# A change to a kernel

A Trainium2 kernel in raw Bass. Each change is traced through the code before it is run; then its result is given, and at the end why.

## The inputs

From the reference program:

~~~python
kernel_name = 'mk_macaron_d1_jaxref_r8_3406a5'
~~~

The reference program's inputs, by name, type and shape:

~~~text
L0_attn_x: float32 [4, 512, 128]
L0_attn_Wq: float32 [128, 1024]
L0_attn_Wk: float32 [128, 1024]
L0_attn_Wv: float32 [128, 1024]
L0_attn_Wo: float32 [1024, 128]
L0_ffn_router_w: float32 [128, 8]
L0_ffn_w1: float32 [8, 128, 128]
L0_ffn_w2: float32 [8, 128, 128]
L0_ffn_shared_gate_up: float32 [128, 256]
L0_ffn_shared_down: float32 [128, 128]
L0_ffn_shared_gate_w: float32 [128, 1]
~~~

## The kernel

This version passes the check below. Parts that the changes do not touch are left out, as marked.

~~~python
import concourse.bass as bass
from concourse import mybir
from contextlib import ExitStack
def macaron_kernel(nc, x_in, wq_in, wk_in, wv_in, wo_in, router_in, w1_in, w2_in, gate_up_in,
                   down_in, shared_gate_in, out):
    fp32 = mybir.dt.float32
    fp32r = mybir.dt.float32r
    int32 = mybir.dt.int32
    ALU = mybir.AluOpType
    ACT = mybir.ActivationFunctionType
    AX = mybir.AxisListType
    ds = bass.ds
    B, S, D = x_in.shape
    E, _, F = w1_in.shape
    HD = 64
    H = wq_in.shape[1] // HD
    BLK = 64
    P = 128
    QT = S // P
    NBLK = S // BLK
    PAIRS = H // 2
    UNITS = B * H
    NE = E + 1
    NH = NE + 1
    EPS = 1e-5
    RSQRT_SEED = float(0x5F3759DF)
    FAR = -3.0e38
    TINY = 2.0 ** -60
    TILES = B * QT
    CR = HD + 2 * NBLK
    ctx = ExitStack()
    with ctx:
        def sb(name, shape, dt=fp32):
            return ctx.enter_context(nc.sbuf_tensor(name, shape, dt))
        def sem(name):
            return ctx.enter_context(nc.semaphore(name))
# ... lines 37 to 39 left out
        w1_hi = sb("w1_hi", [D, NH * F], fp32r)
        w1_lo = sb("w1_lo", [D, NH * F], fp32r)
        w2 = sb("w2", [F, NE * D])
        router_hi = sb("router_hi", [D, P], fp32r)
        router_lo = sb("router_lo", [D, P], fp32r)
        wqkv = sb("wqkv", [D, 3, H * HD])
        wo = sb("wo", [2 * HD, PAIRS * D])
        oT = sb("oT", [2 * HD, B * PAIRS * S])
        w_raw = oT[:, 0:NH * F]
        router_raw = oT[:, 2048:2048 + P]
        sel_raw = oT[:, 4096:4096 + NE * P]
        block_raw = oT[HD:CR, 8192:8192 + S]
        xs_hi = sb("xs_hi", [D, S], fp32r)
        xs_lo = sb("xs_lo", [D, S], fp32r)
# ... lines 54 to 56 left out
        NU = 4
# ... lines 58 to 63 left out
        half = sb("half", [P, 2, 2 * NBLK, BLK // 2])
        pT = sb("pT", [P, QT, S])
        hid = e_sb[:, :, :].rearrange("p g (n s) -> p (g n) s", n=2)
        hc = pT
        logitT = pT[0:NE, :, :].rearrange("e b s -> e (b s)")
        xn = half[:, :, :, :].rearrange("p a b c -> p a (b c)")
        comb = xn[:, 0, :].rearrange("p (t e) -> p t e", e=32)
        rt = qk_pair[:, :, :].rearrange("p a (b c) -> p (a b) c", c=TILES * 16)
        ident = sb("ident", [P, P])
        sel = sb("sel", [P, NE * P], fp32r)
        combT = sb("combT", [P, B * S], fp32r)
        stats = sb("stats", [P, TILES, 6])
        rs = sb("rs", [P, 4, TILES])
        ones8 = sb("ones8", [P, TILES * E])
        reset0 = sb("reset0", [P, TILES * NBLK])
        reset1 = sb("reset1", [P, QT * NBLK])
        far0 = sb("far0", [P, QT * NBLK])
# ... lines 81 to 84 left out
        ctile = sb("ctile", [P, QT, CR])
        psA = ctx.enter_context(nc.psum_tensor("psA", [P, 4, S], fp32))
        psB = [ctx.enter_context(nc.psum_tensor(f"psB{n}", [P, S], fp32)) for n in range(2)]
        psY = ctx.enter_context(nc.psum_tensor("psY", [P, S], fp32))
        psM = ctx.enter_context(nc.psum_tensor("psM", [P, S], fp32))
        cb_banks = (psB[0], psB[1], psM)
        x_in_s = [sem(f"x_in_s{b}") for b in range(B)]; w_in_s = sem("w_in_s"); wa_in_s = sem("wa_in_s")
        r_zero_s = sem("r_zero_s"); r_in_s = sem("r_in_s")
        consts_s = sem("consts_s"); pool_step = sem("pool_step"); split_s = sem("split_s")
        dve_step = sem("dve_step")
        xn_s = sem("xn_s"); xT_ps = sem("xT_ps"); xT_hi_s = sem("xT_hi_s"); xT_lo_s = sem("xT_lo_s")
        logit_ps = sem("logit_ps"); logitT_s = sem("logitT_s"); lt_ps = sem("lt_ps")
        rexp_in = sem("rexp_in"); rexp_s = sem("rexp_s")
        comb_s = sem("comb_s"); combT_ps = sem("combT_ps"); combT_s = sem("combT_s")
        hid_ps = sem("hid_ps"); silu_s = sem("silu_s"); up_s = sem("up_s")
        cb_ps = sem("cb_ps"); hc_s = sem("hc_s"); y_ps = sem("y_ps"); x_s = sem("x_s")
        xs_s = sem("xs_s"); wqk_s = sem("wqk_s"); wv_s = sem("wv_s")
        q_ps = sem("q_ps"); q_hi_s = sem("q_hi_s"); q_lo_s = sem("q_lo_s")
        k_ps = sem("k_ps"); k_hi_s = sem("k_hi_s"); k_lo_s = sem("k_lo_s")
        v_ps = sem("v_ps"); v_s = sem("v_s"); qk0_s = sem("qk0_s"); qk1_s = sem("qk1_s")
# ... lines 105 to 111 left out
        QK_DMAS = 6
        FFN_LAG = 2
        def raw(ap):
            return ap.bitcast(fp32)
        def past(eng, semaphore, count):
            if not isinstance(count, int) or count > 0:
                eng.wait_ge(semaphore, count)
        TURNS = UNITS // NU
        def in_slots(eng, slot):
            for i in (-1, 0):
                for s in range(NU):
                    slot(i, s)
            with eng.Fori(1, TURNS - 1) as i:
                for s in range(NU):
                    slot(i, s)
            for s in range(NU):
                slot(TURNS - 1, s)
        def unit(i, k):
            return i * NU + k
        def pair(i, k):
            return i * (NU // 2) + k // 2
        def is_unit(u):
            return not isinstance(u, int) or 0 <= u < UNITS
        def is_pair(p):
            return not isinstance(p, int) or 0 <= p < UNITS // 2
        @block.sync
        def _(sp):
# ... lines 139 to 142 left out
            for n, w in enumerate((wq_in, wk_in, wv_in)):
                sp.dma_start(wqkv[:, n, :], w).then_inc(wa_in_s, 16)
            sp.dma_start(wo[:, :].rearrange("r (h d) -> r h d", d=D),
                         wo_in.rearrange("(h r) d -> r h d", r=2 * HD)).then_inc(wa_in_s, 16)
            def head_copies(n, h, p, done):
                rows = slice(h * HD, (h + 1) * HD)
                for to in range(2):
                    sp.dma_start(raw(q_hh[n][to * HD:(to + 1) * HD, :]), qk_pair[rows, 0, :])\
                      .then_inc(done, 16)
                sp.dma_start(raw(q_lc[n][0:HD, :]), qk_pair[rows, 1, :]).then_inc(done, 16)
                sp.dma_start(raw(k_hl[n][0:HD, :]), qk_pair[rows, 2, :]).then_inc(done, 16)
                sp.dma_start(raw(k_hb[n][0:HD, :]), qk_pair[rows, 2, :]).then_inc(done, 16)
                sp.dma_start(raw(k_hl[n][HD:2 * HD, :]), qk_pair[rows, 3, :]).then_inc(done, 16)
            def load_xs(b):
                sp.wait_ge(xT_hi_s, B + 1 + b)
                sp.wait_ge(xT_lo_s, B + 1 + b)
                sp.dma_start(raw(xs_hi[:, :]), raw(xT_hi[:, ds(b * S, S)])).then_inc(xs_s, 16)
                sp.dma_start(raw(xs_lo[:, :]), raw(xT_lo[:, ds(b * S, S)])).then_inc(xs_s, 16)
            def slot(i, s):
                u, p = unit(i, s), pair(i, s + NU)
                if is_pair(p):
                    if s % 2 == 0:
                        sp.wait_ge(k_lo_s, p + 1)
                    else:
                        past(sp, sT_ps, QT * (u + 1))
                    head_copies(s, s % 2, p, (qk0_s, qk1_s)[s % 2])
                if s == 2 and is_pair(pair(i, s + 2)) and not (isinstance(i, int) and i < 0):
                    sp.wait_ge(v_ps, pair(i, s + 2))
                    load_xs(unit(i, s + 2) // H)
            load_xs(0)
            in_slots(sp, slot)
            for b in range(B):
                sp.wait_ge(x_s, B + b + 1)
                sp.dma_start(out[b].rearrange("(t p) d -> p t d", p=P),
                             xv[:, b * QT:(b + 1) * QT, :]).then_inc(out_s, 16)
            sp.wait_ge(out_s, 16 * B)
        @block.gpsimd
        def _(pool):
            steps = [0]
            def step(ins):
                steps[0] += 1
                ins.then_inc(pool_step, 1)
                pool.wait_ge(pool_step, steps[0])
            pool.memset(router_raw, 0.0).then_inc(r_zero_s, 1)
            pool.wait_ge(r_zero_s, 1)
            for tile, value in ((ident[:, :], 0.0), (sel_raw, 0.0), (reset0[:, :], 1.0),
                                (reset1[:, :], 1.0), (ones8[:, :], 1.0), (far0[:, :], 0.0),
                                (raw(combT[:, :]), 0.0), (ctile[:, :, :], 0.0), (block_raw, 0.0)):
                step(pool.memset(tile, value))
            step(pool.affine_select(out=ident[:, :], in_=ident[:, :], compare_op=ALU.not_equal, fill=1.0,
                                    base=0, pattern=[[-1, P]], channel_multiplier=1))
            selv = sel_raw[0:2 * NE, :].rearrange("r (e f) -> r e f", f=P)
            for twin in range(2):
                step(pool.affine_select(out=selv, in_=selv, compare_op=ALU.not_equal, fill=1.0,
                                        base=twin * NE, pattern=[[1, NE], [0, P]],
                                        channel_multiplier=-1))
            blv = block_raw.rearrange("r (j k) -> r j k", k=BLK)
            for twin in range(2):
                step(pool.affine_select(out=blv, in_=blv, compare_op=ALU.not_equal, fill=1.0,
                                        base=twin * NBLK, pattern=[[1, NBLK], [0, BLK]],
                                        channel_multiplier=-1))
            for tile, at, value in ((reset0, 0, 0.0), (reset1, NBLK - 1, 0.0), (far0, 0, FAR)):
                tv = tile[:, :].rearrange("p (t j) -> p t j", j=NBLK)
                step(pool.memset(tv[:, :, at:at + 1], value))
            pool.tensor_copy(sel[:, :], sel_raw).then_inc(consts_s, 1)
            pool.wait_ge(consts_s, 1)
            for n in range(NU):
                pool.tensor_copy(k_hb[n][HD:CR, :], block_raw).then_inc(consts_s, 1)
                pool.wait_ge(consts_s, n + 2)
            def split_hi(p, which, used, done):
                past(pool, used, p)
                src = wqkv[:, which, ds((p % PAIRS) * P, P)]
                pool.tensor_copy(w_hi[:, which, :], src).then_inc(done, 1)
                pool.wait_ge(done, 2 * p + 1)
                return src
            def split_lo(src, which, done):
                pool.tensor_tensor(w_lo[:, which, :], src, raw(w_hi[:, which, :]), ALU.subtract)\
                    .then_inc(done, 1)
            QK, VV = slice(0, 2), slice(2, 3)
            def slot(i, s):
                n = unit(i, s + 2)
                if s % 2 == 1:
                    which, used, done, p = QK, k_ps, wqk_s, pair(i, s + 5)
                else:
                    which, used, done, p = VV, v_ps, wv_s, pair(i, s + 2)
                if is_pair(p):
                    src = split_hi(p, which, used, done)
                for g in range(2):
                    if is_unit(n):
                        pool.wait_ge(e_s, 2 * n + g + 1)
                        past(pool, bsum_s, 2 * n + g - 1)
                        ev = e_sb[:, g, :].rearrange("p (j k) -> p j k", k=BLK)
                        pool.tensor_tensor(half[:, g, :, :], ev[:, :, 0:BLK // 2],
                                           ev[:, :, BLK // 2:BLK], ALU.add).then_inc(half_s, 1)
                    if g == 0 and is_pair(p):
                        split_lo(src, which, done)
            pool.wait_ge(wa_in_s, 16 * 4)
            src = split_hi(0, QK, k_ps, wqk_s)
            split_lo(src, QK, wqk_s)
            in_slots(pool, slot)
        @block.scalar
        def _(act):
            act.wait_ge(r_zero_s, 1)
            act.dma_start(router_raw[:, 0:E], router_in).then_inc(r_in_s, 16)
            act.dma_start(router_raw[:, E:NE], shared_gate_in).then_inc(r_in_s, 16)
            act.dma_start(w_raw[:, 0:E * F].rearrange("d (e f) -> d e f", f=F),
                          w1_in.rearrange("e d f -> d e f")).then_inc(w_in_s, 16)
            act.dma_start(w_raw[:, E * F:NH * F], gate_up_in).then_inc(w_in_s, 16)
            act.dma_start(w2[:, 0:E * D].rearrange("f (e d) -> f e d", d=D),
                          w2_in.rearrange("e f d -> f e d")).then_inc(w_in_s, 16)
            act.dma_start(w2[:, E * D:NE * D], down_in).then_inc(w_in_s, 16)
            def turned(norm):
                for b in range(B):
                    act.wait_ge(xT_ps, B * norm + b + 1)
                    nc.scalar.activation(xT_hi[:, b * S:(b + 1) * S], psA[:, b, :], ACT.Copy)\
                        .then_inc(xT_hi_s, 1)
            def ffn(phase):
                turned(2 * phase)
                for b in range(B):
                    act.wait_ge(logit_ps, B * phase + b + 1)
                    nc.scalar.activation(logitT[:, b * S:(b + 1) * S], psB[b % 2][0:NE, :], ACT.Copy)\
                        .then_inc(logitT_s, 1)
                act.wait_ge(rexp_in, phase + 1)
                lv = rt[:, 1, :].rearrange("p (t e) -> p t e", e=16)
                nc.scalar.activation(lv[:, :, 0:E], lv[:, :, 0:E], ACT.Exp).then_inc(rexp_s, 1)
                nc.scalar.activation(lv[:, :, E:NE], lv[:, :, E:NE], ACT.Tanh, scale=0.5)\
                    .then_inc(rexp_s, 1)
                def silu(b, e):
                    g = b + B * phase
                    act.wait_ge(hid_ps, NH * g + e + 1)
                    past(act, hc_s, NE * g + e - 2)
                    nc.scalar.activation(hid[:, e % 3, :], psA[:, e % 4, :], ACT.Silu)\
                        .then_inc(silu_s, 1)
                def experts(b, first):
                    for e in range(NE):
                        silu(b, e)
                        if first and e == 0:
                            for k in range(B):
                                act.wait_ge(combT_ps, B * phase + k + 1)
                                nc.scalar.activation(combT[0:2 * NE, k * S:(k + 1) * S],
                                                     (psM, psY)[k % 2][0:2 * NE, :], ACT.Copy)\
                                    .then_inc(combT_s, 1)
                experts(0, True)
                with act.Fori(1, B) as b:
                    experts(b, False)
            act.wait_ge(w_in_s, 16 * 4)
            act.wait_ge(r_in_s, 32)
            nc.scalar.activation(router_hi[:, :], router_raw, ACT.Copy).then_inc(split_s, 1)
            nc.scalar.activation(w1_hi[:, :], w_raw, ACT.Copy).then_inc(split_s, 1)
            ffn(0)
            turned(1)
# ... lines 294 to 299 left out
            def slot(i, s):
                u, m, n = unit(i, s), unit(i, s + 1), unit(i, s + 2)
                def exps(g):
                    if is_unit(n):
                        act.wait_ge(nm_s, 2 * n + g + 1)
                        past(act, half_s, 2 * n + g - 1)
                        for q in (2 * g, 2 * g + 1):
                            ins = nc.scalar.activation(e_sb[:, g, (q % 2) * S:(q % 2 + 1) * S],
                                                       psA[:, q, :], ACT.Exp,
                                                       bias=nm[:, s % 2, q:q + 1])
                        ins.then_inc(e_s, 1)
                def weighted(k):
                    if is_unit(u):
                        act.wait_ge(sT_ps, QT * u + k + 1)
                        nc.scalar.activation(pT[:, k, :], psB[k % 2][:, :], ACT.Exp).then_inc(pT_s, 1)
                weighted(0)
                weighted(1)
                if is_unit(unit(i, s - 1)):
                    output(unit(i, s - 1), s - 1)
                p, pv = pair(i, s + 4), pair(i, s + 1)
                qk = s % 2 == 0 and is_pair(p)
                if qk:
                    act.wait_ge(q_ps, p + 1)
                    past(act, qk0_s, 16 * QK_DMAS * p)
                    past(act, qk1_s, 16 * QK_DMAS * p)
                    nc.scalar.activation(qk_pair[:, 0, :].bitcast(fp32r), psM[:, :], ACT.Copy,
                                         scale=HD ** -0.5).then_inc(q_hi_s, 1)
                if s % 2 == 1 and is_pair(pv):
                    act.wait_ge(v_ps, pv + 1)
                    nc.scalar.activation(v_st[(s // 2 + 1) % 2][:, :, :].rearrange("p t d -> p (t d)"),
                                         psM[:, :], ACT.Copy).then_inc(v_s, 1)
                exps(0)
                if is_unit(m):
                    act.wait_ge(ln_in, m + 1)
                    nc.scalar.activation(st[:, 2, :], st[:, 2, :], ACT.Ln).then_inc(ln_s, 1)
                weighted(2)
                weighted(3)
                exps(1)
                if is_unit(m):
                    act.wait_ge(cT_ps, m + 1)
                    nc.scalar.activation(q_lc[(s + 1) % NU][HD:CR, :], psA[HD:CR, 0, :], ACT.Copy)\
                        .then_inc(cT_s, 1)
                if qk:
                    act.wait_ge(k_ps, p + 1)
                    nc.scalar.activation(qk_pair[:, 2, :].bitcast(fp32r), psM[:, :], ACT.Copy)\
                        .then_inc(k_hi_s, 1)
            in_slots(act, slot)
            output(UNITS - 1, UNITS - 1)
            for b in range(B):
                act.wait_ge(zT_ps, b + 1)
                nc.scalar.activation(pT[:, b, :], psA[:, b, :], ACT.Copy).then_inc(zT_s, 1)
            ffn(1)
        @block.vector
        def _(dve):
            V = nc.vector
            base, at, turn = [0], [0], [None, 0]
            def post(ins):
                at[0] += 1
                ins.then_inc(dve_step, 1)
                return at[0]
            def need(mark):
                dve.wait_ge(dve_step, base[0] + mark if turn[0] is None
                            else turn[0] * turn[1] + (base[0] + mark))
            def step(ins):
                need(post(ins))
            def norm(phase, ready):
                for b in range(B):
                    ready(b)
                    for t in range(QT * b, QT * (b + 1)):
                        ins = V.bn_stats(stats[:, t, :], x[:, t * D:(t + 1) * D])
                step(ins)
                me, qe, mo, qo = (stats[:, :, k] for k in (1, 2, 4, 5))
                mean, var, y, a = (rs[:, k, :] for k in range(4))
                V.tensor_tensor(a, me, mo, ALU.subtract)
                V.tensor_tensor(mean, me, mo, ALU.add)
                step(V.tensor_tensor(var, qe, qo, ALU.add))
                V.scalar_tensor_tensor(a, a, 0.25, a, ALU.mult, ALU.mult)
                V.tensor_scalar(mean, mean, 0.5, None, ALU.mult)
                step(V.tensor_scalar(var, var, 1.0 / D, EPS, ALU.mult, ALU.add))
                step(V.tensor_tensor(var, var, a, ALU.add))
                step(V.tensor_scalar(y.bitcast(int32), var.bitcast(int32), -0.5, RSQRT_SEED,
                                     ALU.mult, ALU.add))
                for _ in range(3):
                    step(V.scalar_tensor_tensor(a, y, -0.5, var, ALU.mult, ALU.mult))
                    step(V.tensor_tensor(a, a, y, ALU.mult))
                    step(V.scalar_tensor_tensor(y, a, 1.5, y, ALU.add, ALU.mult))
                def lo(b):
                    dve.wait_ge(xT_hi_s, B * phase + b + 1)
                    V.tensor_tensor(xT_lo[:, b * S:(b + 1) * S], psA[:, b, :],
                                    raw(xT_hi[:, b * S:(b + 1) * S]), ALU.subtract)\
                     .then_inc(xT_lo_s, 1)
                for b in range(B):
                    if b >= 2:
                        dve.wait_ge(xT_ps, B * phase + b - 1)
                    for t in range(QT):
                        k = QT * b + t
                        ins = V.tensor_scalar(xn[:, b % 2, t * D:(t + 1) * D], x[:, k * D:(k + 1) * D],
                                              mean[:, k:k + 1], y[:, k:k + 1], ALU.subtract, ALU.mult)
                    ins.then_inc(xn_s, 1)
                    if b >= 1:
                        lo(b - 1)
                lo(B - 1)
            def router(phase):
                logit, ls, m, pc, sel1, sel2, w = (rt[:, n, :].rearrange("p (t e) -> p t e", e=16)
                                                   for n in range(7))
                flat = rt[:, 7, :]
                mask_f, count_f = flat[:, 0:TILES * E], flat[:, TILES * E:2 * TILES * E]
                mask = mask_f.rearrange("p (t e) -> p t e", e=E)
                count = count_f.rearrange("p (t e) -> p t e", e=E)
                def over_e(v):
                    return v.broadcast_to([P, TILES, E])
                dve.wait_ge(lt_ps, phase + 1)
                step(V.tensor_copy(logit[:, :, 0:NE],
                                   psM[:, 0:TILES * 16].rearrange("p (t e) -> p t e", e=16)[:, :, 0:NE]))
                step(V.tensor_reduce(m[:, :, 8:9], logit[:, :, 0:E], AX.X, ALU.max))
                V.tensor_copy(ls[:, :, E:NE], logit[:, :, E:NE])
                V.tensor_tensor(ls[:, :, 0:E], logit[:, :, 0:E], over_e(m[:, :, 8:9]), ALU.subtract)\
                 .then_inc(rexp_in, 1)
                step(V.tensor_tensor(w[:, :, 0:E], logit[:, :, 0:E], over_e(m[:, :, 8:9]), ALU.subtract))
                def first_of(dst):
                    step(V.tensor_tensor_scan(count_f, reset0[:, 0:TILES * E], mask_f, 0.0,
                                              ALU.mult, ALU.add))
                    step(V.scalar_tensor_tensor(dst[:, :, 0:E], count, 1.0, mask,
                                                ALU.is_equal, ALU.mult))
                step(V.tensor_scalar(mask, w[:, :, 0:E], 0.0, None, ALU.is_equal))
                first_of(sel1)
                step(V.scalar_tensor_tensor(w[:, :, 0:E], sel1[:, :, 0:E], FAR, w[:, :, 0:E],
                                            ALU.mult, ALU.add))
                step(V.tensor_reduce(m[:, :, 8:9], w[:, :, 0:E], AX.X, ALU.max))
                step(V.tensor_tensor(mask, w[:, :, 0:E], over_e(m[:, :, 8:9]), ALU.is_equal))
                first_of(sel2)
                step(V.tensor_tensor(sel1[:, :, 0:E], sel1[:, :, 0:E], sel2[:, :, 0:E], ALU.add))
                dve.wait_ge(rexp_s, 2 * phase + 2)
                step(V.tensor_reduce(m[:, :, 9:10], ls[:, :, 0:E], AX.X, ALU.add))
                step(V.reciprocal(m[:, :, 10:11], m[:, :, 9:10]))
                step(V.scalar_tensor_tensor(w[:, :, 0:E], ls[:, :, 0:E], 0.5, sel1[:, :, 0:E],
                                            ALU.mult, ALU.mult))
                V.tensor_tensor(w[:, :, 0:E], w[:, :, 0:E], over_e(m[:, :, 10:11]), ALU.mult)
                step(V.tensor_scalar(w[:, :, E:NE], ls[:, :, E:NE], 0.25, 0.25, ALU.mult, ALU.add))
                step(V.tensor_copy(comb[:, :, 0:NE].bitcast(fp32r), w[:, :, 0:NE]))
                V.tensor_tensor(comb[:, :, NE:2 * NE], w[:, :, 0:NE], comb[:, :, 0:NE],
                                ALU.subtract).then_inc(comb_s, 1)
            def ffn(phase, ready):
                def weigh(b, e):
                    g = b + B * phase
                    dve.wait_ge(silu_s, NE * g + e + 1)
                    src = hid[:, e % 3, :]
                    if e == NE - 1:
                        dve.wait_ge(hid_ps, NH * g + NH)
                        past(dve, hc_s, NE * g)
                        V.tensor_tensor(hid[:, 3, :], src, psA[:, (e + 1) % 4, :], ALU.mult)\
                         .then_inc(up_s, 1)
                        dve.wait_ge(up_s, g + 1)
                        src = hid[:, 3, :]
                    dve.wait_ge(cb_ps, NE * g + e + 1)
                    past(dve, y_ps, NE * g + e - 2)
                    V.tensor_tensor(hc[:, e % 3, :], src, cb_banks[e % 3][:, :], ALU.mult).then_inc(hc_s, 1)
                def add(b):
                    g = b + B * phase
                    dve.wait_ge(y_ps, NE * (g + 1))
                    xb = x[:, ds(b * (QT * D), QT * D)]
                    V.tensor_tensor(xb, xb, psY[:, :], ALU.add).then_inc(x_s, 1)
                norm(2 * phase, ready)
                router(phase)
                for e in range(NE):
                    weigh(0, e)
                with dve.Fori(1, B) as b:
                    for e in range(NE):
                        weigh(b, e)
                        if e == FFN_LAG - 1:
                            add(b - 1)
                add(B - 1)
            step(V.memset(rt[:, :, :], 0.0))
            dve.wait_ge(split_s, 2)
            V.tensor_tensor(router_lo[:, :], router_raw, raw(router_hi[:, :]), ALU.subtract)
            V.tensor_tensor(w1_lo[:, :], w_raw, raw(w1_hi[:, :]), ALU.subtract).then_inc(split_s, 1)
            ffn(0, lambda b: dve.wait_ge(x_in_s[b], 16))
            norm(1, lambda b: dve.wait_ge(x_s, b + 1))
            def tiles(ap):
                return ap.rearrange("p (t j) -> p t j", j=NBLK)
            def each(ap):
                return ap.rearrange("p (t o) -> p t o", o=1).broadcast_to([P, QT, NBLK])
            def slot(i, s):
                m, n = unit(i, s + 1), unit(i, s + 2)
                p = pair(i, s + 4)
                qk = s % 2 == 0 and is_pair(p)
                pm, dd, lsum, back, c = (st[:, k, :] for k in range(5))
                bmax_m, nm_m = bmax[:, (s + 1) % 2, :], nm[:, (s + 1) % 2, :]
                bmax_n, nm_n = bmax[:, s % 2, :], nm[:, s % 2, :]
                def sums(g):
                    dve.wait_ge(half_s, 2 * m + g + 1)
                    V.tensor_reduce(bsum[:, g * 2 * NBLK:(g + 1) * 2 * NBLK], half[:, g, :, :],
                                    AX.X, ALU.add).then_inc(bsum_s, 1)
                def maxima(g):
                    dve.wait_ge(s_ps, 2 * n + g + 1)
                    return post(V.tensor_reduce(
                        bmax_n[:, g * 2 * NBLK:(g + 1) * 2 * NBLK],
                        psA[:, 2 * g:2 * g + 2, :].rearrange("p t (j k) -> p (t j) k", k=BLK),
                        AX.X, ALU.max))
                def negated(g, mark):
                    need(mark)
                    V.tensor_reduce(nm_n[:, 2 * g:2 * g + 2], tiles(bmax_n)[:, 2 * g:2 * g + 2, :],
                                    AX.X, ALU.max, negate=True).then_inc(nm_s, 1)
                if is_unit(m):
                    sums(0)
                    m1 = post(V.tensor_tensor_scan(pm, far0[:, :], bmax_m, FAR, ALU.add, ALU.max))
                if is_unit(n):
                    m3 = maxima(0)
                if is_unit(m):
                    need(m1)
                    m2 = post(V.tensor_tensor(tiles(dd), tiles(pm), each(nm_m), ALU.add))
                if is_unit(n):
                    negated(0, m3)
                if is_unit(m):
                    sums(1)
                    dve.wait_ge(bsum_s, 2 * m + 2)
                    step(V.tensor_tensor_scan(lsum, reset0[:, 0:QT * NBLK], bsum[:, :], 0.0,
                                              ALU.mult, ALU.add))
                    V.tensor_scalar(lsum, lsum, TINY, None, ALU.max).then_inc(ln_in, 1)
                if qk:
                    dve.wait_ge(q_hi_s, p + 1)
                    V.scalar_tensor_tensor(qk_pair[:, 1, :].bitcast(fp32r), psM[:, :], HD ** -0.5,
                                           qk_pair[:, 0, :], ALU.mult, ALU.subtract)\
                     .then_inc(q_lo_s, 1)
                if is_unit(m):
                    dve.wait_ge(ln_s, m + 1)
                    need(m2)
                    step(V.tensor_tensor(lsum, lsum, dd, ALU.subtract))
                    step(V.tensor_tensor_scan(back[:, ::-1], reset1[:, ::-1], lsum[:, ::-1], 0.0,
                                              ALU.mult, ALU.add))
                    step(V.tensor_tensor(tiles(c), each(nm_m), tiles(back), ALU.subtract))
                    step(V.tensor_copy(ctile[:, :, HD:HD + NBLK].bitcast(fp32r), tiles(c)))
                    V.tensor_tensor(ctile[:, :, HD + NBLK:CR], tiles(c), ctile[:, :, HD:HD + NBLK],
                                    ALU.subtract).then_inc(c_s, 1)
                if is_unit(n):
                    m4 = maxima(1)
                    negated(1, m4)
                if qk:
                    dve.wait_ge(k_hi_s, p + 1)
                    V.tensor_tensor(qk_pair[:, 3, :].bitcast(fp32r), psM[:, :], qk_pair[:, 2, :],
                                    ALU.subtract).then_inc(k_lo_s, 1)
            SLOT_MARKS = 9
# ... lines 542 to 556 left out
            for b in range(B):
                dve.wait_ge(z_ps, b + 1)
                xb = x[:, b * (QT * D):(b + 1) * (QT * D)]
                V.tensor_tensor(xb, xb, psB[b % 2][:, :], ALU.add).then_inc(z_s, 1)
            ffn(1, lambda b: dve.wait_ge(z_s, b + 1))
        @block.tensor
        def _(pe):
            T = nc.tensor
            def three(o, w_hi_, w_lo_, r_hi, r_lo):
                T.matmul(o, w_hi_, r_hi, start=True, stop=False)
                T.matmul(o, w_hi_, r_lo, start=False, stop=False)
                return T.matmul(o, w_lo_, r_hi, start=False, stop=True)
            def turn_x(norm):
                for b in range(B):
                    pe.wait_ge(xn_s, B * norm + b + 1)
                    for t in range(QT):
                        ins = T.transpose(psA[:, b, t * P:(t + 1) * P], xn[:, b % 2, t * D:(t + 1) * D],
                                          ident[:, :])
                    ins.then_inc(xT_ps, 1)
            def ffn(phase):
                def hidden(b, j):
                    g = b + B * phase
                    if j >= 4:
                        pe.wait_ge(silu_s, NE * g + j - 3)
                    elif j == 1:
                        past(pe, up_s, g)
                    else:
                        past(pe, silu_s, NE * g)
                    three(psA[:, j % 4, :], w1_hi[:, j * F:(j + 1) * F], w1_lo[:, j * F:(j + 1) * F],
                          xT_hi[:, ds(b * S, S)], xT_lo[:, ds(b * S, S)]).then_inc(hid_ps, 1)
                def combine(b, e):
                    g = b + B * phase
                    past(pe, hc_s, NE * g + e - 2)
                    T.matmul(cb_banks[e % 3][:, :], sel[:, e * P:(e + 1) * P],
                             combT[:, ds(b * S, S)], start=True, stop=True).then_inc(cb_ps, 1)
                def second(b, e):
                    g = b + B * phase
                    pe.wait_ge(hc_s, NE * g + e + 1)
                    if e == 0:
                        past(pe, x_s, g)
                    for t in range(QT):
                        ins = T.matmul(psY[:, t * D:(t + 1) * D], hc[:, e % 3, t * P:(t + 1) * P],
                                       w2[:, e * D:(e + 1) * D], start=(e == 0 and t == 0),
                                       stop=(e == NE - 1 and t == QT - 1), skip_group_check=True)
                    ins.then_inc(y_ps, 1)
                def experts(b, first):
                    for e in range(NE):
                        if not (first and e < 4):
                            hidden(b, e)
                        if e == NE - 1:
                            hidden(b, NE)
                        combine(b, e)
                        if e >= FFN_LAG:
                            second(b, e - FFN_LAG)
                        elif not first:
                            second(b - 1, NE + e - FFN_LAG)
                turn_x(2 * phase)
                if phase == 0:
                    pe.wait_ge(split_s, 3)
                for b in range(B):
                    pe.wait_ge(xT_lo_s, 2 * B * phase + b + 1)
                    if b >= 2:
                        pe.wait_ge(logitT_s, B * phase + b - 1)
                    three(psB[b % 2][:, :], router_hi[:, :], router_lo[:, :],
                          xT_hi[:, b * S:(b + 1) * S], xT_lo[:, b * S:(b + 1) * S]).then_inc(logit_ps, 1)
                pe.wait_ge(logitT_s, B * (phase + 1))
                for t in range(TILES):
                    ins = T.transpose(psM[:, t * 16:t * 16 + NE], logitT[:, t * P:(t + 1) * P],
                                      ident[0:NE, 0:NE])
                ins.then_inc(lt_ps, 1)
                if phase == 0:
                    pe.wait_ge(w_in_s, 16 * 4)
                for j in range(4):
                    hidden(0, j)
                pe.wait_ge(comb_s, phase + 1)
                for b in range(B):
                    if b >= 2:
                        pe.wait_ge(combT_s, B * phase + b - 1)
                    for t in range(QT):
                        ins = T.transpose((psM, psY)[b % 2][0:2 * NE, t * P:(t + 1) * P],
                                          comb[:, b * QT + t, 0:2 * NE], ident[:, :])
                    ins.then_inc(combT_ps, 1)
                pe.wait_ge(combT_s, B * (phase + 1))
                experts(0, True)
                with pe.Fori(1, B) as b:
                    experts(b, False)
                for e in range(NE - FFN_LAG, NE):
                    second(B - 1, e)
            pe.wait_ge(consts_s, 1 + NU)
            ffn(0)
            turn_x(1)
            def slot(i, s):
                u, m, n = unit(i, s), unit(i, s + 1), unit(i, s + 2)
                tn, tu = (s + 2) % NU, s % NU
                def scores(g):
                    if not is_unit(n):
                        return
                    if g == 0:
                        pe.wait_ge((qk0_s, qk1_s)[s % 2], 16 * QK_DMAS * (pair(i, s + 2) + 1))
                    past(pe, e_s, 2 * n + g - 1)
                    for q in (2 * g, 2 * g + 1):
# ... lines 658 to 663 left out
                def scoresT(ks):
# ... lines 665 to 671 left out
                    for k in ks:
                        T.matmul(psB[k % 2][:, :], k_hb[tu][:, k * P:(k + 1) * P], q_lc[tu][:, :],
                                 start=False, stop=True).then_inc(sT_ps, 1)
                def pv(k):
                    if not is_unit(u):
                        return
                    rows = slice((s % 2) * HD, (s % 2 + 1) * HD)
                    if k == 0:
                        pe.wait_ge(v_s, pair(i, s) + 1)
                        past(pe, o_s, u - 1)
                    pe.wait_ge(pT_s, QT * u + k + 1)
# ... lines 683 to 688 left out
                def project(which, done):
                    at = ds((p // PAIRS) * S, S)
                    three(psM[:, :], w_hi[:, which, :], w_lo[:, which, :], xT_hi[:, at], xT_lo[:, at])\
                        .then_inc(done, 1)
# ... lines 693 to 747 left out
_INS = ['L0_attn_x', 'L0_attn_Wq', 'L0_attn_Wk', 'L0_attn_Wv', 'L0_attn_Wo', 'L0_ffn_router_w',
        'L0_ffn_w1', 'L0_ffn_w2', 'L0_ffn_shared_gate_up', 'L0_ffn_shared_down',
        'L0_ffn_shared_gate_w']
def kernel(**inputs):
# ... lines 752 to 757 left out
    for name in _INS:
        a = _np.ascontiguousarray(inputs[name])
        arrays[f"in_{name}"] = a
        args.append(nc.dram_tensor(f"in_{name}", a.shape, _mybir.dt.from_np(a.dtype),
                                   kind="ExternalInput").ap())
    shape = inputs['L0_attn_x'].shape
    args.append(nc.dram_tensor("out_x", shape, _mybir.dt.float32, kind="ExternalOutput").ap())
# ... lines 765 to 768 left out
~~~

## The check

Each version is built for the chip and then run in the instruction-level simulator with its race detector on. The run must end, and the outputs must be finite and agree with the reference within bounds. A version can fail by a data race, a semaphore race, a deadlock, NaN or inf, wrong values, a read of memory that it has not written, or a refusal by the build. The simulator fills memory that was never written with NaN and refuses most reads of bytes that still belong to an earlier tile.

## Change 1, to the kernel above

~~~diff
--- before.py
+++ after.py
@@ -47,7 +47,6 @@
         oT = sb("oT", [2 * HD, B * PAIRS * S])
         w_raw = oT[:, 0:NH * F]
         router_raw = oT[:, 2048:2048 + P]
-        sel_raw = oT[:, 4096:4096 + NE * P]
         block_raw = oT[HD:CR, 8192:8192 + S]
         xs_hi = sb("xs_hi", [D, S], fp32r)
         xs_lo = sb("xs_lo", [D, S], fp32r)
@@ -64,14 +63,11 @@
         half = sb("half", [P, 2, 2 * NBLK, BLK // 2])
         pT = sb("pT", [P, QT, S])
         hid = e_sb[:, :, :].rearrange("p g (n s) -> p (g n) s", n=2)
-        hc = pT
         logitT = pT[0:NE, :, :].rearrange("e b s -> e (b s)")
         xn = half[:, :, :, :].rearrange("p a b c -> p a (b c)")
-        comb = xn[:, 0, :].rearrange("p (t e) -> p t e", e=32)
         rt = qk_pair[:, :, :].rearrange("p a (b c) -> p (a b) c", c=TILES * 16)
+        comb = rt[:, 6, :].rearrange("p (t e) -> p t e", e=16)
         ident = sb("ident", [P, P])
-        sel = sb("sel", [P, NE * P], fp32r)
-        combT = sb("combT", [P, B * S], fp32r)
         stats = sb("stats", [P, TILES, 6])
         rs = sb("rs", [P, 4, TILES])
         ones8 = sb("ones8", [P, TILES * E])
@@ -87,7 +83,7 @@
         psB = [ctx.enter_context(nc.psum_tensor(f"psB{n}", [P, S], fp32)) for n in range(2)]
         psY = ctx.enter_context(nc.psum_tensor("psY", [P, S], fp32))
         psM = ctx.enter_context(nc.psum_tensor("psM", [P, S], fp32))
-        cb_banks = (psB[0], psB[1], psM)
+        y_banks = (psY, psB[0], psB[1])
         x_in_s = [sem(f"x_in_s{b}") for b in range(B)]; w_in_s = sem("w_in_s"); wa_in_s = sem("wa_in_s")
         r_zero_s = sem("r_zero_s"); r_in_s = sem("r_in_s")
         consts_s = sem("consts_s"); pool_step = sem("pool_step"); split_s = sem("split_s")
@@ -95,9 +91,9 @@
         xn_s = sem("xn_s"); xT_ps = sem("xT_ps"); xT_hi_s = sem("xT_hi_s"); xT_lo_s = sem("xT_lo_s")
         logit_ps = sem("logit_ps"); logitT_s = sem("logitT_s"); lt_ps = sem("lt_ps")
         rexp_in = sem("rexp_in"); rexp_s = sem("rexp_s")
-        comb_s = sem("comb_s"); combT_ps = sem("combT_ps"); combT_s = sem("combT_s")
+        ident_s = sem("ident_s")
         hid_ps = sem("hid_ps"); silu_s = sem("silu_s"); up_s = sem("up_s")
-        cb_ps = sem("cb_ps"); hc_s = sem("hc_s"); y_ps = sem("y_ps"); x_s = sem("x_s")
+        y_ps = sem("y_ps"); x_s = sem("x_s")
         xs_s = sem("xs_s"); wqk_s = sem("wqk_s"); wv_s = sem("wv_s")
         q_ps = sem("q_ps"); q_hi_s = sem("q_hi_s"); q_lo_s = sem("q_lo_s")
         k_ps = sem("k_ps"); k_hi_s = sem("k_hi_s"); k_lo_s = sem("k_lo_s")
@@ -160,19 +156,19 @@
                 sp.dma_start(raw(xs_lo[:, :]), raw(xT_lo[:, ds(b * S, S)])).then_inc(xs_s, 16)
             def slot(i, s):
                 u, p = unit(i, s), pair(i, s + NU)
+                if s == 2 and is_pair(pair(i, s + 2)) and not (isinstance(i, int) and i < 0):
+                    sp.wait_ge(v_ps, pair(i, s + 2))
+                    load_xs(unit(i, s + 2) // H)
                 if is_pair(p):
                     if s % 2 == 0:
                         sp.wait_ge(k_lo_s, p + 1)
                     else:
                         past(sp, sT_ps, QT * (u + 1))
                     head_copies(s, s % 2, p, (qk0_s, qk1_s)[s % 2])
-                if s == 2 and is_pair(pair(i, s + 2)) and not (isinstance(i, int) and i < 0):
-                    sp.wait_ge(v_ps, pair(i, s + 2))
-                    load_xs(unit(i, s + 2) // H)
             load_xs(0)
             in_slots(sp, slot)
             for b in range(B):
-                sp.wait_ge(x_s, B + b + 1)
+                sp.wait_ge(x_s, NE * (B + b + 1))
                 sp.dma_start(out[b].rearrange("(t p) d -> p t d", p=P),
                              xv[:, b * QT:(b + 1) * QT, :]).then_inc(out_s, 16)
             sp.wait_ge(out_s, 16 * B)
@@ -185,17 +181,13 @@
                 pool.wait_ge(pool_step, steps[0])
             pool.memset(router_raw, 0.0).then_inc(r_zero_s, 1)
             pool.wait_ge(r_zero_s, 1)
-            for tile, value in ((ident[:, :], 0.0), (sel_raw, 0.0), (reset0[:, :], 1.0),
-                                (reset1[:, :], 1.0), (ones8[:, :], 1.0), (far0[:, :], 0.0),
-                                (raw(combT[:, :]), 0.0), (ctile[:, :, :], 0.0), (block_raw, 0.0)):
+            step(pool.memset(ident[:, :], 0.0))
+            pool.affine_select(out=ident[:, :], in_=ident[:, :], compare_op=ALU.not_equal, fill=1.0,
+                               base=0, pattern=[[-1, P]], channel_multiplier=1).then_inc(ident_s, 1)
+            pool.wait_ge(ident_s, 1)
+            for tile, value in ((reset0[:, :], 1.0), (reset1[:, :], 1.0), (ones8[:, :], 1.0),
+                                (far0[:, :], 0.0), (ctile[:, :, :], 0.0), (block_raw, 0.0)):
                 step(pool.memset(tile, value))
-            step(pool.affine_select(out=ident[:, :], in_=ident[:, :], compare_op=ALU.not_equal, fill=1.0,
-                                    base=0, pattern=[[-1, P]], channel_multiplier=1))
-            selv = sel_raw[0:2 * NE, :].rearrange("r (e f) -> r e f", f=P)
-            for twin in range(2):
-                step(pool.affine_select(out=selv, in_=selv, compare_op=ALU.not_equal, fill=1.0,
-                                        base=twin * NE, pattern=[[1, NE], [0, P]],
-                                        channel_multiplier=-1))
             blv = block_raw.rearrange("r (j k) -> r j k", k=BLK)
             for twin in range(2):
                 step(pool.affine_select(out=blv, in_=blv, compare_op=ALU.not_equal, fill=1.0,
@@ -204,11 +196,9 @@
             for tile, at, value in ((reset0, 0, 0.0), (reset1, NBLK - 1, 0.0), (far0, 0, FAR)):
                 tv = tile[:, :].rearrange("p (t j) -> p t j", j=NBLK)
                 step(pool.memset(tv[:, :, at:at + 1], value))
-            pool.tensor_copy(sel[:, :], sel_raw).then_inc(consts_s, 1)
-            pool.wait_ge(consts_s, 1)
             for n in range(NU):
                 pool.tensor_copy(k_hb[n][HD:CR, :], block_raw).then_inc(consts_s, 1)
-                pool.wait_ge(consts_s, n + 2)
+                pool.wait_ge(consts_s, n + 1)
             def split_hi(p, which, used, done):
                 past(pool, used, p)
                 src = wqkv[:, which, ds((p % PAIRS) * P, P)]
@@ -267,24 +257,16 @@
                 nc.scalar.activation(lv[:, :, 0:E], lv[:, :, 0:E], ACT.Exp).then_inc(rexp_s, 1)
                 nc.scalar.activation(lv[:, :, E:NE], lv[:, :, E:NE], ACT.Tanh, scale=0.5)\
                     .then_inc(rexp_s, 1)
-                def silu(b, e):
+                def experts(b):
                     g = b + B * phase
-                    act.wait_ge(hid_ps, NH * g + e + 1)
-                    past(act, hc_s, NE * g + e - 2)
-                    nc.scalar.activation(hid[:, e % 3, :], psA[:, e % 4, :], ACT.Silu)\
-                        .then_inc(silu_s, 1)
-                def experts(b, first):
                     for e in range(NE):
-                        silu(b, e)
-                        if first and e == 0:
-                            for k in range(B):
-                                act.wait_ge(combT_ps, B * phase + k + 1)
-                                nc.scalar.activation(combT[0:2 * NE, k * S:(k + 1) * S],
-                                                     (psM, psY)[k % 2][0:2 * NE, :], ACT.Copy)\
-                                    .then_inc(combT_s, 1)
-                experts(0, True)
+                        act.wait_ge(hid_ps, NH * g + e + 1)
+                        past(act, y_ps, NE * g + e - 2)
+                        nc.scalar.activation(hid[:, e % 3, :], psA[:, e % 4, :], ACT.Silu)\
+                            .then_inc(silu_s, 1)
+                experts(0)
                 with act.Fori(1, B) as b:
-                    experts(b, False)
+                    experts(b)
             act.wait_ge(w_in_s, 16 * 4)
             act.wait_ge(r_in_s, 32)
             nc.scalar.activation(router_hi[:, :], router_raw, ACT.Copy).then_inc(split_s, 1)
@@ -334,11 +316,11 @@
                     nc.scalar.activation(st[:, 2, :], st[:, 2, :], ACT.Ln).then_inc(ln_s, 1)
                 weighted(2)
                 weighted(3)
-                exps(1)
                 if is_unit(m):
                     act.wait_ge(cT_ps, m + 1)
                     nc.scalar.activation(q_lc[(s + 1) % NU][HD:CR, :], psA[HD:CR, 0, :], ACT.Copy)\
                         .then_inc(cT_s, 1)
+                exps(1)
                 if qk:
                     act.wait_ge(k_ps, p + 1)
                     nc.scalar.activation(qk_pair[:, 2, :].bitcast(fp32r), psM[:, :], ACT.Copy)\
@@ -400,8 +382,9 @@
                         lo(b - 1)
                 lo(B - 1)
             def router(phase):
-                logit, ls, m, pc, sel1, sel2, w = (rt[:, n, :].rearrange("p (t e) -> p t e", e=16)
-                                                   for n in range(7))
+                logit, ls, m, sel1, sel2 = (rt[:, n, :].rearrange("p (t e) -> p t e", e=16)
+                                            for n in range(5))
+                w = comb
                 flat = rt[:, 7, :]
                 mask_f, count_f = flat[:, 0:TILES * E], flat[:, TILES * E:2 * TILES * E]
                 mask = mask_f.rearrange("p (t e) -> p t e", e=E)
@@ -436,45 +419,42 @@
                                             ALU.mult, ALU.mult))
                 V.tensor_tensor(w[:, :, 0:E], w[:, :, 0:E], over_e(m[:, :, 10:11]), ALU.mult)
                 step(V.tensor_scalar(w[:, :, E:NE], ls[:, :, E:NE], 0.25, 0.25, ALU.mult, ALU.add))
-                step(V.tensor_copy(comb[:, :, 0:NE].bitcast(fp32r), w[:, :, 0:NE]))
-                V.tensor_tensor(comb[:, :, NE:2 * NE], w[:, :, 0:NE], comb[:, :, 0:NE],
-                                ALU.subtract).then_inc(comb_s, 1)
             def ffn(phase, ready):
-                def weigh(b, e):
+                def gate(b):
                     g = b + B * phase
-                    dve.wait_ge(silu_s, NE * g + e + 1)
-                    src = hid[:, e % 3, :]
-                    if e == NE - 1:
-                        dve.wait_ge(hid_ps, NH * g + NH)
-                        past(dve, hc_s, NE * g)
-                        V.tensor_tensor(hid[:, 3, :], src, psA[:, (e + 1) % 4, :], ALU.mult)\
-                         .then_inc(up_s, 1)
-                        dve.wait_ge(up_s, g + 1)
-                        src = hid[:, 3, :]
-                    dve.wait_ge(cb_ps, NE * g + e + 1)
-                    past(dve, y_ps, NE * g + e - 2)
-                    V.tensor_tensor(hc[:, e % 3, :], src, cb_banks[e % 3][:, :], ALU.mult).then_inc(hc_s, 1)
-                def add(b):
+                    dve.wait_ge(silu_s, NE * (g + 1))
+                    dve.wait_ge(hid_ps, NH * (g + 1))
+                    past(dve, y_ps, NE * g)
+                    V.tensor_tensor(hid[:, 3, :], hid[:, (NE - 1) % 3, :], psA[:, (NH - 1) % 4, :],
+                                    ALU.mult).then_inc(up_s, 1)
+                def add(b, e):
                     g = b + B * phase
-                    dve.wait_ge(y_ps, NE * (g + 1))
-                    xb = x[:, ds(b * (QT * D), QT * D)]
-                    V.tensor_tensor(xb, xb, psY[:, :], ALU.add).then_inc(x_s, 1)
+                    dve.wait_ge(y_ps, NE * g + e + 1)
+                    past(dve, x_s, NE * g + e)
+                    for t in range(QT):
+                        xt = x[:, ds(b * (QT * D) + t * D, D)]
+                        weight = comb[:, ds(b * QT + t, 1), e:e + 1].rearrange("p a e -> p (a e)")
+                        ins = V.scalar_tensor_tensor(xt, y_banks[e % 3][:, t * D:(t + 1) * D],
+                                                     weight, xt, ALU.mult, ALU.add)
+                    ins.then_inc(x_s, 1)
+                def experts(b):
+                    for e in range(NE):
+                        if e == NE - FFN_LAG - 1:
+                            gate(b)
+                        add(b, e)
                 norm(2 * phase, ready)
+                if phase == 0:
+                    dve.wait_ge(split_s, 2)
+                    V.tensor_tensor(router_lo[:, :], router_raw, raw(router_hi[:, :]), ALU.subtract)
+                    V.tensor_tensor(w1_lo[:, :], w_raw, raw(w1_hi[:, :]), ALU.subtract)\
+                     .then_inc(split_s, 1)
                 router(phase)
-                for e in range(NE):
-                    weigh(0, e)
+                experts(0)
                 with dve.Fori(1, B) as b:
-                    for e in range(NE):
-                        weigh(b, e)
-                        if e == FFN_LAG - 1:
-                            add(b - 1)
-                add(B - 1)
+                    experts(b)
             step(V.memset(rt[:, :, :], 0.0))
-            dve.wait_ge(split_s, 2)
-            V.tensor_tensor(router_lo[:, :], router_raw, raw(router_hi[:, :]), ALU.subtract)
-            V.tensor_tensor(w1_lo[:, :], w_raw, raw(w1_hi[:, :]), ALU.subtract).then_inc(split_s, 1)
             ffn(0, lambda b: dve.wait_ge(x_in_s[b], 16))
-            norm(1, lambda b: dve.wait_ge(x_s, b + 1))
+            norm(1, lambda b: dve.wait_ge(x_s, NE * (b + 1)))
             def tiles(ap):
                 return ap.rearrange("p (t j) -> p t j", j=NBLK)
             def each(ap):
@@ -584,20 +564,18 @@
                         past(pe, silu_s, NE * g)
                     three(psA[:, j % 4, :], w1_hi[:, j * F:(j + 1) * F], w1_lo[:, j * F:(j + 1) * F],
                           xT_hi[:, ds(b * S, S)], xT_lo[:, ds(b * S, S)]).then_inc(hid_ps, 1)
-                def combine(b, e):
-                    g = b + B * phase
-                    past(pe, hc_s, NE * g + e - 2)
-                    T.matmul(cb_banks[e % 3][:, :], sel[:, e * P:(e + 1) * P],
-                             combT[:, ds(b * S, S)], start=True, stop=True).then_inc(cb_ps, 1)
                 def second(b, e):
                     g = b + B * phase
-                    pe.wait_ge(hc_s, NE * g + e + 1)
-                    if e == 0:
-                        past(pe, x_s, g)
+                    if e < NE - 1:
+                        pe.wait_ge(silu_s, NE * g + e + 1)
+                        src = hid[:, e % 3, :]
+                    else:
+                        pe.wait_ge(up_s, g + 1)
+                        src = hid[:, 3, :]
+                    past(pe, x_s, NE * g + e - 2)
                     for t in range(QT):
-                        ins = T.matmul(psY[:, t * D:(t + 1) * D], hc[:, e % 3, t * P:(t + 1) * P],
-                                       w2[:, e * D:(e + 1) * D], start=(e == 0 and t == 0),
-                                       stop=(e == NE - 1 and t == QT - 1), skip_group_check=True)
+                        ins = T.matmul(y_banks[e % 3][:, t * D:(t + 1) * D], src[:, t * P:(t + 1) * P],
+                                       w2[:, e * D:(e + 1) * D], start=True, stop=True)
                     ins.then_inc(y_ps, 1)
                 def experts(b, first):
                     for e in range(NE):
@@ -605,7 +583,6 @@
                             hidden(b, e)
                         if e == NE - 1:
                             hidden(b, NE)
-                        combine(b, e)
                         if e >= FFN_LAG:
                             second(b, e - FFN_LAG)
                         elif not first:
@@ -619,32 +596,22 @@
                         pe.wait_ge(logitT_s, B * phase + b - 1)
                     three(psB[b % 2][:, :], router_hi[:, :], router_lo[:, :],
                           xT_hi[:, b * S:(b + 1) * S], xT_lo[:, b * S:(b + 1) * S]).then_inc(logit_ps, 1)
+                for j in range(4):
+                    hidden(0, j)
                 pe.wait_ge(logitT_s, B * (phase + 1))
                 for t in range(TILES):
                     ins = T.transpose(psM[:, t * 16:t * 16 + NE], logitT[:, t * P:(t + 1) * P],
                                       ident[0:NE, 0:NE])
                 ins.then_inc(lt_ps, 1)
-                if phase == 0:
-                    pe.wait_ge(w_in_s, 16 * 4)
-                for j in range(4):
-                    hidden(0, j)
-                pe.wait_ge(comb_s, phase + 1)
-                for b in range(B):
-                    if b >= 2:
-                        pe.wait_ge(combT_s, B * phase + b - 1)
-                    for t in range(QT):
-                        ins = T.transpose((psM, psY)[b % 2][0:2 * NE, t * P:(t + 1) * P],
-                                          comb[:, b * QT + t, 0:2 * NE], ident[:, :])
-                    ins.then_inc(combT_ps, 1)
-                pe.wait_ge(combT_s, B * (phase + 1))
                 experts(0, True)
                 with pe.Fori(1, B) as b:
                     experts(b, False)
                 for e in range(NE - FFN_LAG, NE):
                     second(B - 1, e)
-            pe.wait_ge(consts_s, 1 + NU)
+            pe.wait_ge(ident_s, 1)
             ffn(0)
             turn_x(1)
+            pe.wait_ge(consts_s, NU)
             def slot(i, s):
                 u, m, n = unit(i, s), unit(i, s + 1), unit(i, s + 2)
                 tn, tu = (s + 2) % NU, s % NU
~~~

### Trace

1. Diff in order.
 - Buffers: `sel_raw`, `sel`, `combT` and `hc` go. `comb` moves from `xn` (in `half`) to `rt[:, 6, :]` (in `qk_pair`).
 - PSUM: `cb_banks` becomes `y_banks = (psY, psB[0], psB[1])`.
 - Semaphores: `comb_s`, `combT_ps`, `combT_s`, `cb_ps` and `hc_s` go; `ident_s` comes. `x_s` counts NE per batch.
 - SP: `load_xs` moves ahead of `head_copies`; the output wait is rescaled.
 - Pool: `ident` is built first and signals `ident_s`. The other memsets follow, and `consts_s` ends at NU.
 - ACT: silu waits on `y_ps`; the combT copies go; the `cT_s` copy precedes `exps(1)`.
 - DVE: `w = comb`; `gate` and a weighted `add` per expert replace `weigh`; the `router_lo`/`w1_lo` split follows `norm`.
 - PE: `combine` and the comb transposes go; `second` reads `hid` and writes `y_banks`; hidden 0..3 come earlier; the `w_in_s` wait goes. The `consts_s` wait moves after `turn_x(1)`, and `ident_s` takes its place.

2. Sizes. `mask_f` and `count_f` together need 2·TILES·E within one `rt` row of TILES·16, and the max goes to column 8, which fits E = 8, NE = 9, NH = 10. `psA` has four banks indexed by b, which fits B = 4. Then TILES = 16, an `rt` row is 256 wide, and rows 0 to 7 exist. `logit, ls, m, sel1, sel2` are rows 0..4, `comb` is row 6, and the masks are row 7: no overlap.

3. Is the new product the same mathematics? `second` gives psum[token, D] = hid[F, token]ᵀ @ w2[F, D] for tile t. The weight `comb[:, b*QT+t, e]` is per token on the same partitions. `scalar_tensor_tensor(xt, y, weight, xt, mult, add)` adds weight·y to x. It has one PSUM tensor input and one SBUF tensor input, plus a [P,1] scalar of fp32, within the Trainium skill's PSUM limit of one PSUM tensor input per VectorE instruction. The weight's offset is dynamic inside `Fori`; the Trainium skill does not say whether a pointer scalar may take one, so a small doubt remains there.

4. `hid` slots. Silu (g, e) waits `y_ps >= 9g+e-2`. For g=0, e=3 that is 1, so expert 0, the reader of slot 0, is done. For g=1, e=0 it is 7, which is expert 6, also slot 0. For g=1, e=2 it is 9; expert 8's matmul waits `up_s`, so `gate` has read slot 2. Slot 3 is guarded by `past(dve, y_ps, NE * g)`. All slot reuse is ordered.

5. Banks of y. `second` (0,3) waits `x_s >= 1`, so the add that read psY has finished. At g=3, e=8 it waits 33, so expert 5's add on psB[1] is done. The logits in psB are drained first by `pe.wait_ge(logitT_s, B * (phase + 1))`. Every matmul starts and stops its own group, so clearing the bits of a whole bank loses no partial sum.

6. Can `gate` deadlock? At b=0 it comes before add 6 and needs `silu_s >= 9`, `hid_ps >= 10`. Silu 8 needs `y_ps >= 6`; second 5 needs `x_s >= 3`, and adds 0..5 precede the gate. PE issues hidden 8 and 9 before second 6. Hidden 9 needs silu 5, which needs `y_ps >= 3`. Hidden (1,1) needs `up_s >= 1`, which the gate posts before adds 6..8. For b=3 the trailing `second` loop supplies experts 7 and 8. No cycle.

7. Hidden 0..3 moved before the logit transposes. Their psA banks held turned x; the router loop has waited `xT_lo_s` for all four b, and each `lo` itself waited for the ACT copy. `w1_hi` and `w1_lo` are covered by `split_s >= 3`. The removed `w_in_s` wait matters for `w2`: ACT waited `w_in_s >= 64` before its `split_s` increments, so PE inherits that order. The DVE split after `norm` causes no cycle, since ACT splits before `turned(0)`.

8. Now the pool start. Who else relied on the removed PE wait `pe.wait_ge(consts_s, 1 + NU)`? It stood before `ffn(0)`, hence before `lt_ps`, and DVE's router opens with `dve.wait_ge(lt_ps, phase + 1)`. Thus every pool constant used by the router was ordered before DVE through PE. Now PE waits only `ident_s >= 1`, which pool posts by the affine_select on `ident`, ahead of `(reset0[:, :], 1.0)` in the memset list and ahead of the later `(reset0, 0, 0.0)` memset.

9. Which constant does router(0) read? `first_of(sel1)` runs `V.tensor_tensor_scan(count_f, reset0[:, 0:TILES * E], mask_f, ...)`: columns 0..127 of `reset0`, all written by pool after `ident_s`. DVE's waits before it are `dve_step`, `x_in_s`, `xT_hi_s`, `xT_ps`, `split_s`, `lt_ps` and `rexp_in`'s partners. `x_in_s` comes from input loading. `xT_hi_s` and the first two `split_s` come from ACT, whose only printed pool wait so far is `r_zero_s >= 1`, posted earlier still. `xT_ps` and `lt_ps` come from PE, which carries only `ident_s = 1`.

10. Could another path close it? `pool_step` is waited on by pool alone. `consts_s` is waited on by pool itself and by PE after `turn_x(1)`, which is after PE's `ffn(0)`. The DVE code from its start to the scan is printed in full. The Trainium skill's overview says engines are independent and synchronise only through semaphores, so pool running early in practice gives no order. The write and read of `reset0` are therefore unordered.

11. Others: `far0`, `reset1`, `ctile` and `k_hb` are first used in the attention slots. PE takes `consts_s >= NU` before its slots, so anything DVE takes from PE's slots is ordered; parts of those lines are left out. The `rt`/`qk_pair` reuse is ordered by `x_s`, then norm(1), then PE's projection. The SP move of `load_xs` and the ACT move of the cT copy depend on PE's slot order, which is left out; `exps(0)` still reads psA bank 0 before the cT copy.

12. Weighing: the numerics, slots and gate hold. The `reset0` edge is missing on every schedule, and phase 0 meets it before any attention slot. The dynamic scalar is a smaller chance of a refusal. The forecast is a data race reported between the pool memsets of `reset0` and the DVE scan in router(0).

Verdict before the run: it fails with a data race (chance of passing: 6 in 100).

### Result

The version failed with a data race.

~~~text
RaceCondition: Single-core race (core 0)
READ(reset0) without proper synchronization with prior op WRITE(reset0) which is Pool instruction #9, but this READ is only synchronized with Pool instructions through #8.
Prior Instruction I-212 :  PL Memset wait:S[ident_s]>=1 out=[dt.float32@reset0_set:[[128, 128], [1, 128]]] mode=Const constant=1065353216  update:S[pool_step]++1
Current Instruction I-1287 : DVE TensorScalarPtr wait:S[dve_step]>=19 out=[dt.float32@qk_pair_set+1920:[[2048, 128], [1, 128]]] in=[dt.float32@reset0_set:[[128, 128], [1, 128]], 0, dt.float32@qk_pair_set+1792:[[2048, 128], [1, 128]]] op0=AluOpType.mult reverse0=False op1=AluOpType.add reverse1=False apply_transpose=False is_tensor_scalar_addr=False is_scalar_tensor_tensor=True is_tensor_tensor_scan=True negate_second_output=False  update:S[dve_step]++1
~~~

## Trying a fix

Steps 8 to 10 found this: the Pool memset of `reset0` (Pool #9, I-212) and the DVE scan I-1287 lack an edge, since the DVE is synchronized only through #8. DVE needs a Pool count; `consts_s >= NU` before `router(phase)` covers every constant at once.

~~~diff
--- before.py
+++ after.py
@@ -445,4 +445,5 @@
                 norm(2 * phase, ready)
                 if phase == 0:
+                    dve.wait_ge(consts_s, NU)
                     dve.wait_ge(split_s, 2)
                     V.tensor_tensor(router_lo[:, :], router_raw, raw(router_hi[:, :]), ALU.subtract)
~~~

Pool waits for each memset and each `k_hb` copy, so the full `consts_s` count orders all writes of `reset0`, its column 0 memset included, before the scan, and `reset1`, `far0` and `ctile` before later DVE use. Pool reaches NU without any wait on DVE, so no cycle forms. What remains is a second fault hidden behind the first: the dynamic scalar in `add`, or the moved SP and ACT steps in attention, whose PE order is left out. Chance of passing: 80 in 100.

The patched version passed the check.

The run confirms that the DVE wait removes the race and that no second fault shows; it was not run on a chip. The patch cures the fault but adds more order than needed: `router_lo`, `w1_lo` and, through `split_s`, PE's logit and first hidden matmuls now also wait for every `k_hb` copy. The wait could stand after that split, just before `router(phase)`. The feared dynamic scalar was accepted.

## Why change 1 failed

In the passing kernel PE's early wait on the constants protected DVE indirectly, because PE posted `lt_ps` after it and the router waits for `lt_ps`.

The rule comes from the Trainium skill's overview: engines run in parallel and synchronise only through semaphores. A chip has the same missing order; a late memset would give the scan wrong resets. Whether timing would expose it is not run.

The trace in hindsight. The forecast was right. Steps 8 to 10 decided it, and the message confirms the pair. Step 9 has one slip that does not change the outcome: it lists `rexp_in`'s partners among DVE's waits before the scan, but DVE only posts `rexp_in` there, and its wait on `rexp_s` stands after both `first_of` calls. Step 3's doubt over the dynamic scalar is settled as far as build and simulator go, since the patched version keeps it and passed. Step 11 rested partly on left-out PE lines for the `load_xs` and `cT_s` moves; the patched version keeps both moves and passed.

To carry over. When a wait on one engine is removed, moved later or narrowed to an earlier signal, list every other engine that inherited its order through a later semaphore. Check that each buffer those engines read still has a path from its writer, and that each buffer they overwrite has a path from its last reader and writer.
